# Transformer stack with cross-attention, mixture-of-experts and latent-attention layers

A Trainium2 kernel in raw Bass, and a series of changes to it. Each change is traced through the code, then its result is given.

The kernel keeps the activations of 4 batches of 512 tokens in `x` and runs cross-attention, expert and latent-attention stages over them. In the stages X0 and X3 the values and the output weight are multiplied per batch by `fold_values`, from the two buffers of `VBD_at` into PSUM, and the scalar engine copies the product into `VW`. `cross` then takes 16 tiles of 128 tokens through `skewed_loop`: scores and transposes on the tensor engine, shift, sums and update on the vector engine, exponentials and PSUM copies on the scalar engine, normalisation on GPSIMD. Each step carries a lag, on the tensor, vector and scalar engines steps 0 to 2 are unrolled, and step 3 is the first inside `Fori`. Counting semaphores order the engines, and several start with credits, such as 2 on `vw_ps` and 1 on `vw_sb`.

## The inputs

The reference program's inputs, by name, type and shape:

~~~text
x: float32 [4, 512, 128]
ctx_1024: float32 [4, 77, 128]
mask_BxSxS2_bk0: bool [4, 512, 77]
mask_Bx1x1xS2_bf1: bool [4, 1, 1, 77]
g_xattn: float32 [4]
g_ffn: float32 [4]
L0_xattn_Wq: float32 [128, 128]
L0_xattn_bq: float32 [128]
L0_xattn_Wk: float32 [128, 128]
L0_xattn_bk: float32 [128]
L0_xattn_Wv: float32 [128, 128]
L0_xattn_bv: float32 [128]
L0_xattn_Wo: float32 [128, 128]
L0_xattn_bo: float32 [128]
L0_ffn_router_w: float32 [128, 8]
L0_ffn_router_b: float32 [8]
L0_ffn_expert_w: float32 [8, 128, 128]
L0_ffn_expert_b: float32 [8, 128]
L1_xattn_Wq: float32 [128, 128]
L1_xattn_Wk: float32 [128, 128]
L1_xattn_Wv: float32 [128, 128]
L1_xattn_gq: float32 [128]
L1_xattn_bq: float32 [128]
L1_xattn_gk: float32 [128]
L1_xattn_bk: float32 [128]
L1_xattn_gv: float32 [128]
L1_xattn_bv: float32 [128]
L1_ffn_gate_w: float32 [8, 128]
L1_ffn_wg: float32 [8, 512, 128]
L1_ffn_bg: float32 [8, 512]
L1_ffn_wi: float32 [8, 512, 128]
L1_ffn_bi: float32 [8, 512]
L1_ffn_wo: float32 [8, 128, 512]
L1_ffn_bo: float32 [8, 128]
L2_xattn_Wq: float32 [128, 1024]
L2_xattn_bq: float32 [1024]
L2_xattn_Wk: float32 [128, 1024]
L2_xattn_bk: float32 [1024]
L2_xattn_Wv: float32 [128, 1024]
L2_xattn_bv: float32 [1024]
L2_xattn_Wo: float32 [1024, 128]
L2_xattn_bo: float32 [128]
L2_ffn_g1: float32 [128]
L2_ffn_Wq: float32 [128, 128]
L2_ffn_Wdkv: float32 [128, 64]
L2_ffn_Wuk: float32 [64, 128]
L2_ffn_Wuv: float32 [64, 128]
L2_ffn_Wo: float32 [128, 128]
L2_ffn_g2: float32 [128]
L2_ffn_gate_w: float32 [128, 8]
L2_ffn_w1: float32 [8, 128, 256]
L2_ffn_w2: float32 [8, 256, 128]
L3_xattn_w_q: float32 [128, 128]
L3_xattn_b_q: float32 [128]
L3_xattn_w_k: float32 [128, 128]
L3_xattn_b_k: float32 [128]
L3_xattn_w_v: float32 [128, 128]
L3_xattn_b_v: float32 [128]
L3_xattn_w_o: float32 [128, 128]
L3_xattn_b_o: float32 [128]
L3_ffn_Wp1: float32 [128, 128]
L3_ffn_bp1: float32 [128]
L3_ffn_Wp2: float32 [128, 8]
L3_ffn_bp2: float32 [8]
L3_ffn_W1: float32 [8, 128, 256]
L3_ffn_b1: float32 [8, 256]
L3_ffn_W2: float32 [8, 256, 128]
L3_ffn_b2: float32 [8, 128]
L3_ffn_Wo: float32 [128, 128]
L3_ffn_bo: float32 [128]
~~~

## The kernel

This version passes the check below. Parts that the changes do not touch are left out, as marked.

~~~python
import numpy as np
import concourse.bass as bass
from concourse import mybir
from contextlib import ExitStack
F32 = mybir.dt.float32
BF16 = mybir.dt.bfloat16
F16 = mybir.dt.float16
U8 = mybir.dt.uint8
ALU = mybir.AluOpType
ACT = mybir.ActivationFunctionType
AX = mybir.AxisListType
B, S, D = 4, 512, 128
KEYS = 77
H, HD = 16, 8
HD2 = 64
P = 128
TB = S // P
NT = B * TB
HK = H * KEYS
CK = B * KEYS
NC = -(-HK // P)
LAST = HK - (NC - 1) * P
E = 8
# ... lines 24 to 26 left out
LAT = 64
VE = HD + 1
PIECES = 3
PSCALE = 1024.0
BANK = 512
NEG = -3.0e38
SEL = HID2 + J2 + J2 * D + 1
TOP1, TOP2, TOP2N = 8, 19, 18
LN_EPS, RMS_EPS = 1e-5, 1e-6
X0, F0, X1, F1, X2, MLA, MOE, X3, F3 = range(9)
KV1 = 2
ROUNDS = {X0: 1, F0: 1, X1: 2, F1: 1, X2: 1, MLA: 2, MOE: 1, X3: 1, F3: 1}
TURNED = {X0: 1, F0: 1, X1: 2, F1: 1, X2: 1, MLA: 1, MOE: 1, X3: 1, F3: 1}
# ... lines 40 to 43 left out
X_NEW = {X0: NT, F0: B + NT, X1: NT, F1: B + NT * E, X2: NT, MLA: B, MOE: NT * E, X3: B + NT, F3: B}
XNEW0 = {s: 2 + sum(X_NEW[i] for i in range(s)) for s in range(10)}
LAYER = {X0: 0, X1: 1, X2: 2, X3: 3}
KV_PS0 = {X0: 0, X1: 2, X2: 3, X3: 3 + H}
KV_SB0 = {X0: 0, X2: 2, X3: 2 + H}
FOLD = {X0: 0, X1: 1, X3: 2}
UNIT0 = {F1: 0, MOE: B * E * J1}
BLOCKS = [(i, j) for i in range(TB) for j in range(i + 1)]
class Tile:
# ... lines 53 to 56 left out
    def slot(self, m):
        return self.k % m
def skewed_loop(eng, steps, total, unroll):
    deep = max(lag for _, lag in steps)
    turns = (total - deep) // unroll
    t = 0
    while t < total + deep:
        if t == deep and turns > 1:
            with eng.Fori(0, turns) as g:
                for i in range(unroll):
                    for f, lag in steps:
                        f(Tile(g, unroll, t + i - lag))
            t += turns * unroll
        else:
            for f, lag in steps:
                if 0 <= t - lag < total:
                    f(Tile(None, unroll, t - lag))
            t += 1
# ... lines 75 to 81 left out
GROUPS = {
    "a": [("ident", P), ("hm", H), ("desc", E), ("gates", 8), ("ctxT", CK),
          ("0wq", D), ("0wk", D), ("0wv", D), ("0wo", D), ("0b", 3), ("0bo", D)],
    "b": [("0we", E * D), ("0eb", D), ("0rw", E), ("0rb", E),
          ("1wq", D), ("1wkv", 2 * D), ("1gb", 6), ("1gw", E), ("1bo", D)],
    "c": [("2wqT", 8 * D), ("2wk", 8 * D), ("2wv", 8 * D), ("2wo", 8 * D), ("2b", 24), ("2bo", D), ("2cm", KEYS)],
    "d": [("mwq", D), ("mwd", LAT), ("mwuk", D), ("mwuv", D), ("mwo", D), ("mg", 2), ("mgw", E), ("mcm", P)],
    "e": [("3wq", D), ("3wk", D), ("3wv", D), ("3wo", D), ("3b", 3), ("3bo", D), ("rot", P),
          ("wp1", D), ("bp1", 1), ("wp2", E), ("bp2", E), ("3fwo", D), ("3fbo", D)],
}
PLACE = {}
WIDTH = {}
# ... lines 94 to 100 left out
PACKED = _at
def build(nc, x_in, packed, w_ffn1, w_moe, w_ffn3, rope, mask1, mask3, out):
    ctx = ExitStack()
    with ctx:
        def sb(name, shape, dt=F32):
            return ctx.enter_context(nc.sbuf_tensor(name, shape, dt))
        def sem(name):
            return ctx.enter_context(nc.semaphore(name))
        W = sb("W", [P, PACKED])
        def w(name, rows=P):
            a, n = PLACE[name]
            return W[0:rows, a:a + n]
        x = sb("x", [P, NT, D])
        FT = sb("FT", [P, B * S])
        xn_s = sb("xn_s", [P, TB, D])
# ... lines 116 to 119 left out
        KBD = sb("KBD", [P, B, HK])
        VW = sb("VW", [P, B, NC, D])
        VBD = sb("VBD", [P, HK])
        att = sb("att", [P, 4, HK])
        PT = sb("PT", [P, 2, NC, P])
        C = sb("C", [P, B * HK])
        U = sb("U", [P, 3 * E * HID1])
        mask_u8 = sb("mask_u8", [P, NT * KEYS], U8)
        mask3_u8 = sb("mask3_u8", [P, CK], U8)
        bo3 = sb("bo3", [P, D])
        identb = sb("identb", [P, P], BF16)
        cmaskb = sb("cmaskb", [P, HK], BF16)
        diagb = sb("diagb", [P, P], BF16)
        tg = sb("tg", [P, 8])
        stats = sb("stats", [P, NT, 6])
        mv = sb("mv", [P, NT, 2])
        ve = sb("ve", [P, NT])
        msq = sb("msq", [P, NT])
        rstd = sb("rstd", [P, NT])
        minus_half = sb("minus_half", [P, TB])
        mx = sb("mx", [P, 2, H])
        rs = sb("rs", [P, 2, H])
        ri = sb("ri", [P, 2, H])
        negm = sb("negm", [P, 2, TB])
        rec = sb("rec", [P, TB])
        o_sum = sb("o_sum", [P, TB, VE])
        w_all = sb("w_all", [P, NT, E])
        w_c = sb("w_c", [P, TB, E])
        G3 = sb("G3", [P, 6, B, E])
        hp_s = sb("hp_s", [P, B])
        m4 = sb("m4", [P, B, E])
        r_s = att[:, :, :].rearrange("p a n -> p (a n)")[:, 4096:4096 + S].rearrange("p (i d) -> p i d", d=D)
        att_flat = att[:, :, :].rearrange("p a n -> p (a n)")
        wT_s = att_flat[0:E, 2 * HK:2 * HK + B * S].rearrange("e (i p) -> e i p", p=P)
        wT_c = PT[0:E, 0, 0:TB, :]
        G = att[:, :, :].rearrange("p a n -> p (a n)")[:, 0:12 * NT * E].rearrange("p (k t e) -> p k t e", k=12, e=E)
        xn_at = (xn_s, PT[:, 1, 4:8, :])
        VBD_at = (VBD[:, :], att[:, 3, :])
        mask3_f = att[:, 1, 0:CK]
        kT_s = att[:, 0, 0:CK]
        vT_s = PT[:, 0, 0:4, :].rearrange("p c n -> p (c n)")[:, 0:CK]
        kA_s = att[:, 0, 2 * CK:3 * CK]
        kB_s = att[:, 0, 3 * CK:4 * CK]
        kT2 = att[:, 0:2, :].rearrange("p a n -> p (a n)").rearrange("p (c n) -> p c n", n=CK)
        vT2 = att[:, 2:4, :].rearrange("p a n -> p (a n)").rearrange("p (c n) -> p c n", n=CK)
        VWT = U[:, 4096:4096 + B * HK].rearrange("p (b n) -> p b n", b=B)
        y = U[:, 9100:9100 + NT * D].rearrange("p (t d) -> p t d", d=D)
        cosT = U[:, 11264:11264 + S]
        sinT = U[:, 11264 + S:11264 + 2 * S]
        WG1 = U[:, 0:E * HID1].rearrange("p (e n) -> p e n", e=E)
        WI1 = U[:, E * HID1:2 * E * HID1].rearrange("p (e n) -> p e n", e=E)
        WO1 = U[:, 2 * E * HID1:3 * E * HID1].rearrange("p (e j d) -> p e j d", e=E, d=D)
        bgi = sb("bgi", [P, 2, E, J1])
        W1M = U[:, 0:E * HID2].rearrange("p (e n) -> p e n", e=E)
        W2M = U[:, E * HID2:2 * E * HID2].rearrange("p (e j d) -> p e j d", e=E, d=D)
        W3F = U[:, 4096:4096 + E * SEL].rearrange("p (e n) -> p e n", e=E)
        mneg = C[:, 0:NT * KEYS].rearrange("p (t k) -> p t k", k=KEYS)
        KT = C[:, 0:B * S]
        VP = KBD[:, :, :].rearrange("p b n -> p (b n)")[:, 0:NT * H * PIECES * VE // 2].bitcast(BF16)\
            .rearrange("p (t h c d) -> p t h c d", h=H, c=PIECES, d=VE)
        v_rest = VBD[:, 0:S]
        PH = PT[:, :, :, :].rearrange("p a c n -> p (a c n)").bitcast(F16)\
            .rearrange("p (a l c n) -> p a l c n", a=2, l=2, n=P)
        rope_a, rope_b = PT[:, 0, 4:8, :].rearrange("p c n -> p (c n)"), PT[:, 1, 0:4, :].rearrange("p c n -> p (c n)")
        nb3 = C[:, 0:B * HK // 2].bitcast(BF16).rearrange("p (b n) -> p b n", b=B)
        qh = VBD[:, 0:2 * S].rearrange("p (a n) -> p a n", a=2)
        Pm = att[:, :, :].rearrange("p a n -> p (a n)")[:, 0:2 * TB * S].rearrange("p (a i n) -> p a i n", a=2, i=TB)
        o_s = C[:, B * S:2 * B * S].rearrange("p (t d) -> p t d", d=D)
        c_s = C[:, B * S:2 * B * S]
        R0 = 12 * NT * E
        sg = att_flat[:, R0:R0 + 2 * S].rearrange("p (a n) -> p a n", a=2)
        hh = att_flat[:, R0 + 2 * S:R0 + 4 * S].rearrange("p (a n) -> p a n", a=2)
        sel = att[:, 0:2, 0:SEL]
        wide = PT[:, :, 0:E, :]
        hsum = PT[:, :, E, :]
        ps = ctx.enter_context(nc.psum_tensor("ps", [P, 8, BANK], F32))
        flat = ps[:, :, :].rearrange("p b n -> p (b n)")
        ld = {g: sem(f"loaded_{g}") for g in list(GROUPS) + ["x", "f1", "bgi", "moe", "f3", "rope", "m1", "m3"]}
        consts = sem("consts")
# ... lines 199 to 209 left out
        kv_ps, kv_sb, kv_chain = sem("kv_ps"), sem("kv_sb"), sem("kv_chain")
        kbd, vbd, vw_ps, vw_sb, vw_bo = map(sem, ("kbd_done", "vbd_done", "vw_ps", "vw_sb", "vw_bo"))
        fold_ps, fold_act, fold_dve = sem("fold_ps"), sem("fold_act"), sem("fold_dve")
        staged, scores, scores_read, rowmax, shifted = map(sem, ("q_staged", "scores", "scores_read", "rowmax", "shifted"))
# ... lines 214 to 227 left out
        CREDITS = [(turned, 1), (turned_sb, 1), (vw_ps, 2), (vw_sb, 1), (e0_ps, 2), (e0_read, 2), (e0_summed, 2), (gated, 2), (down_ps, 2),
# ... lines 229 to 231 left out
        def tiles_before(s):
            return LAYER[s] * NT
        def wait(eng, sm, value):
            if isinstance(value, int) and value <= 0:
                return
            eng.wait_ge(sm, value)
        def fold_bank(s, b):
            return 3 if s in (X0, X3) and b >= 2 else 0
        def turn_bank(s, b):
            return 5 if s in (X0, F0, F1, MOE) and b % 2 == 1 else 7
        def tok(b, i, n=1):
            return bass.ds(b * TB + i, n)
# ... lines 244 to 292 left out
        def _(pe):
            mm = pe.matmul
            ident = w("ident")
            pe.wait_ge(ld["a"], 16)
            def turn(nth, rounds, rows=P, s=None, b=0):
                pe.wait_ge(s_xn, TB * rounds)
                two = s is not None and turn_bank(s, 1) != 7
                pe.wait_ge(turned_sb, nth if two else nth + 1)
                bank = 7 if s is None else turn_bank(s, b)
                for i in range(TB):
                    t = pe.transpose(ps[:, bank, i * rows:(i + 1) * rows], xn_at[nth % 2][0:rows, i, :],
                                     ident[0:rows, 0:rows])
                t.then_inc(turned, 1)
            def prepare(s, after):
                starts(pe, s)
                first = B if s == MLA else 0
                ahead = 1 if turn_bank(s, 1) != 7 else 0
                for b in range(B + ahead):
                    if b < B:
                        if b == 0 and ahead:
                            pe.wait_ge(turned_sb, TURN0[s] + 1)
                        turn(TURN0[s] + b, ROUND0[s] + first + b + 1, s=s, b=b)
                    if after is not None and b >= ahead:
                        after(b - ahead)
            def turned_copied(s, b):
                pe.wait_ge(turned_sb, TURN0[s] + b + 2)
            def route(s, b, weight):
                turned_copied(s, b)
                for i in range(TB):
                    t = mm(ps[:, 6, (b * TB + i) * E:(b * TB + i + 1) * E],
                           FT[:, (b * TB + i) * P:(b * TB + i + 1) * P], weight, start=True, stop=True)
                t.then_inc(router_ps, 1)
            def weighted_bias(n, rows):
                pe.wait_ge(w_ready, n + 1)
                for b in range(B):
                    for i in range(TB):
                        t = pe.transpose(ps[0:E, 2 + b, i * P:(i + 1) * P], w_all[:, b * TB + i, :], ident)
                    t.then_inc(wT_ps, 1)
                for b in range(B):
                    pe.wait_ge(wT_sb, n * B + b + 1)
                    for i in range(TB):
                        t = mm(ps[:, 2 + b, i * D:(i + 1) * D], wT_s[:, b * TB + i, :], rows, start=True, stop=True)
                    t.then_inc(wb_ps, 1)
            def fold_values(s, wo, b):
                n = FOLD[s] * B + b
                pe.wait_ge(vbd, n + 1)
                pe.wait_ge(vw_sb, n + 1)
                for c in range(NC):
                    m = P if c < NC - 1 else LAST
                    t = mm(ps[0:m, fold_bank(s, b) + c // 4, (c % 4) * D:(c % 4 + 1) * D], VBD_at[b % 2][:, c * P:c * P + m], wo,
                           start=True, stop=True)
                t.then_inc(vw_ps, 1)
            def keys_values(s):
                starts(pe, s)
                if s in (X0, X3):
                    l = LAYER[s]
                    pe.wait_ge(ld["a" if s == X0 else "e"], 16)
                    mm(ps[:, 0, 0:CK], w(f"{l}wk"), w("ctxT"), start=True, stop=True).then_inc(kv_ps, 1)
                    mm(ps[:, 1, 0:CK], w(f"{l}wv"), w("ctxT"), start=True, stop=True).then_inc(kv_ps, 1)
                    pe.wait_ge(kv_sb, KV_SB0[s] + 2)
                    if s == X3:
                        mm(ps[:, 2, 0:CK], w("rot"), kT_s, start=True, stop=True).then_inc(kv_ps, 1)
                        pe.wait_ge(kv_chain, 3)
                    fold_values(s, w(f"{l}wo"), 0)
                elif s == X1:
                    for b in range(B):
                        t = mm(ps[0:KEYS, b // 2, (b % 2) * 2 * D:(b % 2 + 1) * 2 * D],
                               w("ctxT")[:, b * KEYS:(b + 1) * KEYS], w("1wkv"), start=True, stop=True)
                    t.then_inc(kv_ps, 1)
                    for r in range(KV1):
                        turn(TURN0[X1] - KV1 + r, ROUND0[X1] - KV1 + r + 1, rows=KEYS)
                    fold_values(s, ident, 0)
                else:
                    pe.wait_ge(ld["c"], 16)
                    for u in range(H):
                        if u >= 6:
                            pe.wait_ge(kv_sb, KV_SB0[X2] + u - 5)
                        wt = w("2wk") if u % 2 == 0 else w("2wv")
                        c = u // 2
                        mm(ps[:, u % 6, 0:CK], wt[:, c * D:(c + 1) * D], w("ctxT"), start=True, stop=True)\
                            .then_inc(kv_ps, 1)
                    pe.wait_ge(kv_sb, KV_SB0[X2] + H)
                    for u in range(3 * H):
                        if u >= 6:
                            pe.wait_ge(fold_act if u % 2 == 0 else fold_dve, (u - 6) // 2 + 1)
                        h, k = divmod(u, 3)
                        c, r = h // 2, HD2 * (h % 2)
                        rows = slice(r, r + HD2)
                        lhs = (w("2wqT")[rows, c * D:(c + 1) * D],
                               w("2b")[rows, c:c + 1].to_broadcast([HD2, P]),
                               w("2wo")[rows, c * D:(c + 1) * D])[k]
                        rhs = (kT2, kT2, vT2)[k][rows, c, :]
                        mm(ps[:, u % 6, 0:CK], lhs, rhs, start=True, stop=True).then_inc(fold_ps, 1)
                    pe.wait_ge(fold_act, 3 * H // 2)
                    pe.wait_ge(fold_dve, 3 * H // 2)
                    for b in range(B):
                        if b >= 2:
                            pe.wait_ge(fold_act, 3 * H // 2 + b - 1)
                        for c in range(NC):
                            m = P if c < NC - 1 else LAST
                            k = 3 * (b % 2) + c // 4
                            t = pe.transpose(ps[0:m, k, (c % 4) * D:(c % 4 + 1) * D], VWT[:, b, c * P:c * P + m],
                                             ident)
                        t.then_inc(fold_ps, 1)
            def cross(s):
                n0 = tiles_before(s)
                def score(t):
                    pe.wait_ge(staged, t.n + n0 + 1)
                    if s in (X1, X2):
                        pe.wait_ge(scores_read, t.n + (LAYER[s] - 1) * NT + 1)
                    else:
                        pe.wait_ge(shifted, t.n + n0 + 1)
                    causal = s == X2 and t.k % TB == 0
                    for c in range(3):
                        a, z = c * BANK, min((c + 1) * BANK, HK)
                        m = mm(flat[:, a:z], qs[:, t.slot(2), :], batch(KBD, t.group)[:, a:z],
                               start=True, stop=not (causal or s == X3))
                        if causal:
                            m = mm(flat[:, a:z], identb[:, :], cmaskb[:, a:z], start=False, stop=True)
                        if s == X3:
                            m = mm(flat[:, a:z], identb[:, :], batch(nb3, t.group)[:, a:z], start=False, stop=True)
                    m.then_inc(scores, 1)
                def turn_probs(t):
                    pe.wait_ge(probs, t.n + n0 + 3)
                    if isinstance(t.n, int) and t.n == 0 and s in (X0, X3):
                        pe.wait_ge(vw_sb, (FOLD[s] + 1) * B + 1)
                    for k in range(3):
                        pe.wait_ge(probsT, t.n * 3 + 3 * n0 + k + 1)
                        for c in range(4 * k, min(4 * k + 4, NC)):
                            m = P if c < NC - 1 else LAST
                            q = pe.transpose(ps[0:m, 3 + k, (c % 4) * P:(c % 4 + 1) * P],
                                             att[:, 2 + t.slot(2), c * P:c * P + m], ident)
                        q.then_inc(probsT_ps, 1)
                    if isinstance(t.n, int) and t.n == 0 and s in (X0, X3):
                        pe.wait_ge(vw_bo, {X0: 1, X3: 3}[s])
                def late_fold(t):
                    if s in (X0, X3) and isinstance(t.n, int) and t.n + 2 < B:
                        fold_values(s, w(f"{LAYER[s]}wo"), t.n + 2)
                def product(t):
                    pe.wait_ge(x_new, t.n + XNEW0[s] + (B if s == X3 else 0) - 1)
                    for k in range(3):
                        pe.wait_ge(probsT, t.n * 3 + 3 * n0 + k + 4)
                        for c in range(4 * k, min(4 * k + 4, NC)):
                            m = P if c < NC - 1 else LAST
                            q = mm(ps[:, 6 + t.slot(2), 0:D], PT[0:m, t.slot(2), c, :],
                                   batch(VW, t.group)[0:m, c * D:(c + 1) * D], start=(c == 0), stop=(c == NC - 1))
                    q.then_inc(attn_out, 1)
                if s != X2:
                    pe.wait_ge(kbd, FOLD[s] + 1)
                if s == X1:
                    pe.wait_ge(vw_sb, (FOLD[s] + 1) * B + 1)
                elif s == X2:
                    pe.wait_ge(vw_bo, 2)
                else:
                    pe.wait_ge(vw_sb, FOLD[s] * B + 3)
                if s == X2:
                    pe.wait_ge(bf_done, 3)
                if s == X3:
                    pe.wait_ge(nb_set, 1)
                skewed_loop(pe, [(score, 0), (late_fold, 0), (product, 3), (turn_probs, 2)], NT, TB)
            def experts(s, J, wg, wi, wo):
                units = E * J
                u0 = UNIT0[s]
                bias = 1 if s == F1 else 0
                per = E * TB + bias
                x0 = XNEW0[s]
                pe.wait_ge(x_new, x0)
                def chunk(c):
                    def up(u):
                        e, j = divmod(u, J)
                        if s == F1:
                            pe.wait_ge(gated, c * units + u0 + u + 1)
                        else:
                            pe.wait_ge(silu, c * units + u0 + u - 1)
                        t = mm(ps[:, u % 2, :], wg[:, e, j * P:(j + 1) * P], FT[:, cols(c)], start=True, stop=True)
                        if wi is not None:
                            t = mm(ps[:, 2 + u % 2, :], wi[:, e, j * P:(j + 1) * P], FT[:, cols(c)],
                                   start=True, stop=True)
                        t.then_inc(up_ps, 1)
                    def down(u):
                        e, j = divmod(u, J)
                        if s == F1:
                            pe.wait_ge(gated, c * units + u0 + u + 3)
                        else:
                            pe.wait_ge(silu, c * units + u0 + u + 1)
                        if j == 0:
                            pe.wait_ge(x_new, c * per + (bias if e >= 2 else 0) + (e - 1) * TB + x0)
                        for i in range(TB):
                            t = mm(ps[:, 4 + e % 2, i * D:(i + 1) * D], hh[:, u % 2, i * P:(i + 1) * P], wo[:, e, j, :],
                                   start=(j == 0 and i == 0), stop=(j == J - 1 and i == TB - 1))
                        t.then_inc(down_ps, 1)
                    up(0)
                    for u in range(1, units):
                        up(u)
                        if s == F1 and u == 1:
                            pe.wait_ge(scratch_w, c + 1)
                            for i in range(TB):
                                t = pe.transpose(ps[0:E, 6, i * P:(i + 1) * P], w_c[:, i, :], ident)
                            t.then_inc(wT_ps, 1)
                        down(u - 1)
                        if s == F1 and u == 2:
                            pe.wait_ge(wT_sb, c + B + 1)
                            for i in range(TB):
                                t = mm(ps[:, 7, i * D:(i + 1) * D], wT_c[:, i, :], w("1bo", E), start=True, stop=True)
                            t.then_inc(wb_ps, 1)
                    down(units - 1)
                with pe.Fori(0, B) as c:
                    chunk(c)
            keys_values(X0)
            def q0(b):
                turned_copied(X0, b)
                mm(ps[:, 6, :], w("0wq"), xnT_s[:, :], start=True, stop=True).then_inc(q_ps, 1)
            prepare(X0, q0)
            fold_values(X0, w("0wo"), 1)
            cross(X0)
            pe.wait_ge(ld["b"], 16)
            prepare(F0, lambda b: route(F0, b, w("0rw")))
            weighted_bias(0, w("0eb", E))
            def experts0(t):
                pe.wait_ge(e0_staged, t.n + 1)
                pe.wait_ge(e0_read, t.n + 1)
                for c in range(2):
                    m = mm(ps[:, 6 * t.slot(2) + c, :], qs[:, t.slot(2), :], w("0we")[:, c * BANK:(c + 1) * BANK],
                           start=True, stop=True)
                m.then_inc(e0_ps, 1)
            skewed_loop(pe, [(experts0, 0)], NT, TB)
            keys_values(X1)
            def q1(b):
                turned_copied(X1, b)
                for i in range(TB):
                    t = mm(ps[:, 3 + b, i * D:(i + 1) * D], xnT_s[:, i * P:(i + 1) * P], w("1wq"), start=True, stop=True)
                t.then_inc(q_ps, 1)
            prepare(X1, q1)
            for b in range(1, B):
                fold_values(X1, ident, b)
            for b in range(B):
                turn(TURN0[X1] + B + b, ROUND0[X1] + B + b + 1)
            cross(X1)
            prepare(F1, lambda b: route(F1, b, w("1gw")))
            pe.wait_ge(ld["f1"], 16)
            experts(F1, J1, WG1, WI1, WO1)
            keys_values(X2)
            prepare(X2, None)
            cross(X2)
            pe.wait_ge(ld["d"], 16)
            def latents(b):
                turned_copied(MLA, b)
                mm(ps[:, 6, :], w("mwq"), xnT_s[:, :], start=True, stop=True).then_inc(mla_ps, 1)
                mm(ps[0:LAT, 5, :], w("mwd"), xnT_s[:, :], start=True, stop=True).then_inc(mla_ps, 1)
# ... lines 542 to 556 left out
            pe.wait_ge(bf_done, 3)
            def score(t):
                n = t.n
                b, _ = batch_and_head(t)
                pe.wait_ge(head_q, n + 1)
                for i in range(TB):
# ... lines 563 to 565 left out
                    mm(ps[:, i, 0:z], qh[:, t.slot(2), i * P:(i + 1) * P], KT[:, bass.ds(b * S, z)], start=False, stop=True,
                       skip_group_check=True).then_inc(m_scores, 1)
            def turn_probs(t):
                n = t.n
                for k in range(3):
                    pe.wait_ge(m_probsT, n * 3 + k + 1)
                    for c in range(4 * k, min(4 * k + 4, len(BLOCKS))):
# ... lines 573 to 575 left out
                        q = pe.transpose(ps[:, 4 + k, (c % 4) * P:(c % 4 + 1) * P],
                                         Pm[:, t.slot(2), i, j * P:(j + 1) * P], ident)
                    q.then_inc(m_probsT_ps, 1)
            def weigh(t):
# ... lines 580 to 582 left out
                for c, (i, j) in enumerate(BLOCKS):
                    if c % 4 == 0:
                        pe.wait_ge(m_probsT, n * 3 + c // 4 + 4)
                    for half in range(2):
                        q = mm(ps[:, 7, i * PIECES * VE:(i + 1) * PIECES * VE], PH[:, t.slot(2), half, c, :],
                               values_of(b, j, h), start=(j == 0 and half == 0), stop=(j == i and half == 1))
                q.then_inc(m_attn, 1)
            skewed_loop(pe, [(score, 0), (turn_probs, 1), (weigh, 2)], B * H, 2)
            pe.wait_ge(m_normed, B * H + 1)
            for b in range(B):
                for i in range(TB):
                    t = pe.transpose(ps[:, b, i * P:(i + 1) * P], o_s[:, b * TB + i, :], ident)
                t.then_inc(ot_ps, 1)
            for b in range(B):
# ... lines 597 to 641 left out
        def _(act):
# ... lines 643 to 655 left out
            def copy_vw(b, k0):
# ... lines 657 to 660 left out
                return go(vw[0:LAST, 9 * D:10 * D], ps[0:LAST, k0 + 2, D:2 * D], ACT.Copy)
            def fold_values(s, b):
                n = b + FOLD[s] * B
                act.wait_ge(vw_ps, n + 3)
                copy_vw(b, fold_bank(s, b)).then_inc(vw_sb, 1)
            def keys_values(s):
                starts(act, s)
                if s in (X0, X3):
                    b_ = w(f"{LAYER[s]}b")
                    act.wait_ge(ld["a" if s == X0 else "e"], 16)
                    act.wait_ge(kv_ps, KV_PS0[s] + 1)
                    go(kT_s, ps[:, 0, 0:CK], ACT.Identity, bias=b_[:, 1:2]).then_inc(kv_sb, 1)
                    act.wait_ge(kv_ps, KV_PS0[s] + 2)
                    go(vT_s, ps[:, 1, 0:CK], ACT.Identity, bias=b_[:, 2:3]).then_inc(kv_sb, 1)
                    fold_values(s, 0)
                elif s == X1:
                    act.wait_ge(ld["b"], 16)
                    gb = w("1gb")
                    for r, dst in enumerate((kT_s, vT_s)):
                        act.wait_ge(turned, TURN0[X1] - KV1 + r + 2)
                        go(dst, ps[:, 7, 0:CK], ACT.Identity, scale=gb[:, 2 + 2 * r:3 + 2 * r],
                           bias=gb[:, 3 + 2 * r:4 + 2 * r]).then_inc(turned_sb, 1)
                    fold_values(s, 0)
                else:
                    act.wait_ge(ld["c"], 16)
                    for u in range(H):
                        c = u // 2
                        act.wait_ge(kv_ps, KV_PS0[X2] + u + 1)
                        k = 8 if u % 2 == 0 else 16
                        go((kT2 if u % 2 == 0 else vT2)[:, c, :], ps[:, u % 6, 0:CK], ACT.Identity,
                           bias=w("2b")[:, k + c:k + c + 1]).then_inc(kv_sb, 1)
                    for u in range(0, 3 * H, 2):
                        act.wait_ge(fold_ps, u + 1)
                        go(folded(u), ps[:, u % 6, 0:CK].rearrange("p (b k) -> p b k", k=KEYS), ACT.Copy)\
                            .then_inc(fold_act, 1)
                    for b in range(B):
                        act.wait_ge(fold_ps, 3 * H + b + 1)
                        copy_vw(b, 3 * (b % 2)).then_inc(fold_act, 1)
            def cross(s, scale):
                n0 = tiles_before(s)
                def stage(t):
                    act.wait_ge(scores, t.n + n0 + 1)
                    go(qs[:, t.slot(2), :], FT[:, bass.ds(t.n * P, P)], ACT.Copy).then_inc(staged, 1)
                def exponent(t):
                    act.wait_ge(shifted, t.n + n0 + 2)
                    act.wait_ge(probsT_ps, t.n * 3 + 3 * n0 + 3)
                    go(att[:, 2 + t.slot(2), :], att[:, t.slot(2), :], ACT.Exp, scale=scale).then_inc(expd, 1)
                def evacuate(t):
                    act.wait_ge(attn_out, t.n + n0 + 1)
                    for k in range(3):
                        act.wait_ge(probsT_ps, t.n * 3 + 3 * n0 + k + 7)
                        if k < 2:
                            go(PT[:, t.slot(2), 4 * k:4 * k + 4, :].rearrange("p c n -> p (c n)"), ps[:, 3 + k, :],
                               ACT.Copy).then_inc(probsT, 1)
                        else:
                            go(PT[:, t.slot(2), 8, :], ps[:, 5, 0:P], ACT.Copy)
                            go(PT[0:LAST, t.slot(2), 9, :], ps[0:LAST, 5, P:2 * P], ACT.Copy).then_inc(probsT, 1)
                def late_fold(t):
                    if s in (X0, X3) and isinstance(t.n, int) and t.n + 2 < B:
                        fold_values(s, t.n + 2)
                skewed_loop(act, [(stage, 0), (evacuate, 3), (exponent, 1), (late_fold, 0)], NT, TB)
# ... lines 722 to 852 left out
        def _(pool):
# ... lines 854 to 879 left out
            def cross(s):
                n0 = tiles_before(s)
                def normalize(t):
                    pool.wait_ge(recip, t.n + n0 + 1)
                    p = heads(att[:, 2 + t.slot(2), :])
                    tt(p, p, over_keys(ri[:, t.slot(2), :]), ALU.mult).then_inc(probs, 1)
                skewed_loop(pool, [(normalize, 0)], NT, TB)
# ... lines 887 to 889 left out
            pool.wait_ge(ld["m1"], 16)
            pool.tensor_scalar(C[:, 0:NT * KEYS], mask_u8[:, :], 1.0e9, -1.0e9, ALU.mult, ALU.add).then_inc(mneg_set, 1)
            roots(F0)
            values_and_roots(X1)
# ... lines 894 to 923 left out
        def _(dve):
# ... lines 925 to 979 left out
            def add_output_bias(s):
                if s == X2:
                    dve.wait_ge(fold_act, 3 * H // 2 + B)
                else:
                    dve.wait_ge(vw_sb, (FOLD[s] + 1) * B + 1)
                tt(VW[:, :, 0, :], VW[:, :, 0, :], w(f"{LAYER[s]}bo").unsqueeze(1).to_broadcast([P, B, D]), ALU.add)\
                    .then_inc(vw_bo, 1)
            def cross(s):
                n0 = tiles_before(s)
                def shift(t):
                    a = heads(att[:, t.slot(2), :])
                    dve.wait_ge(scores, t.n + n0 + 3)
                    dve.wait_ge(expd, t.n + n0 + 1)
                    src = heads(flat[:, 0:HK])
                    if s == X1:
                        m = mneg[:, bass.ds(t.n, 1), :].to_broadcast([P, H, KEYS])
                        stt(a, src, HD ** -0.5, m, ALU.mult, ALU.add).then_inc(scores_read, 1)
                    if s == X2:
                        tt(att[:, t.slot(2), :], flat[:, 0:HK], batch(C[:, :].rearrange("p (b n) -> p b n", b=B), t.group), ALU.add)\
                            .then_inc(scores_read, 1)
                    if s in (X1, X2):
                        src = a
                        dve.wait_ge(scores_read, t.n + (LAYER[s] - 1) * NT + 2)
                    v.tensor_reduce(mx[:, t.slot(2), :], src, AX.X, ALU.max).then_inc(rowmax, 1)
                    dve.wait_ge(rowmax, t.n + n0 + 1)
                    tt(a, src, over_keys(mx[:, t.slot(2), :]), ALU.subtract).then_inc(shifted, 1)
                def total(t):
                    dve.wait_ge(expd, t.n + n0 + 3)
                    v.tensor_reduce(rs[:, t.slot(2), :], heads(att[:, 2 + t.slot(2), :]), AX.X, ALU.add)\
                        .then_inc(rowsum, 1)
                    dve.wait_ge(rowsum, t.n + n0 + 1)
                    dve.wait_ge(probs, t.n + n0 + 1)
                    v.reciprocal(ri[:, t.slot(2), :], rs[:, t.slot(2), :]).then_inc(recip, 1)
                def update(t):
                    dve.wait_ge(attn_out, t.n + n0 + 3)
                    xt = x[:, bass.ds(t.n, 1), :].rearrange("p t d -> p (t d)")
                    stt(xt, ps[:, 6 + t.slot(2), 0:D], tg[:, LAYER[s]:LAYER[s] + 1], xt, ALU.mult, ALU.add)\
                        .then_inc(x_new, 1)
                def late_bias(t):
                    if s in (X0, X3) and isinstance(t.n, int) and t.n == 1:
                        add_output_bias(s)
                skewed_loop(dve, [(shift, 0), (total, 1), (late_bias, 0), (update, 3)], NT, TB)
            def gate(s, n, base, tanh):
                c = Chain(dve, gate_chain, base)
                g = lambda k: G[:, k, :, :]
                one = lambda k: G[:, 3, :, k:k + 1]
                wide_ = lambda a: a.to_broadcast([P, NT, E])
                desc = w("desc").unsqueeze(1).to_broadcast([P, NT, E])
                lg = ps[:, 6, 0:NT * E].rearrange("p (i e) -> p i e", e=E)
                dve.wait_ge(router_ps, (n + 1) * B)
                def first_largest(src, k, m, m2):
                    c.link(v.tensor_reduce(one(m), src, AX.X, ALU.max))
                    c.link(tt(g(k), src, wide_(one(m)), ALU.subtract))
                    c.link(stt(g(k + 1), g(k), 0.0, desc, ALU.is_ge, ALU.mult))
                    c.link(v.tensor_reduce(one(m2), g(k + 1), AX.X, ALU.max))
                    c.link(tt(g(k + 1), g(k + 1), wide_(one(m2)), ALU.is_equal))
                    return g(k + 1)
                if s == F0:
                    c.link(tt(g(0), lg, w("0rb").unsqueeze(1).to_broadcast([P, NT, E]), ALU.add))
                    c.link(v.tensor_reduce(one(0), g(0), AX.X, ALU.max))
                    c.link(tt(g(1), g(0), wide_(one(0)), ALU.subtract))
                    c.link(stt(g(5), g(1), 0.0, desc, ALU.is_ge, ALU.mult))
                    c.link(v.tensor_reduce(one(1), g(5), AX.X, ALU.max))
                    c.link(tt(g(5), g(5), wide_(one(1)), ALU.is_equal))
                    dve.wait_ge(exp_gate, n + 1)
                    c.link(v.tensor_reduce(one(2), g(2), AX.X, ALU.add))
                    c.link(v.reciprocal(one(3), one(2)))
                    stt(w_all[:, :, :], g(5), tanh, wide_(one(3)), ALU.mult, ALU.mult).then_inc(w_ready, 1)
                    dve.wait_ge(w_ready, n + 1)
                    assert c.k == TOP1, c.k
                    return
                c.link(v.tensor_copy(g(0), lg))
                oh1 = first_largest(g(0), 4, 0, 1)
                c.link(stt(g(6), oh1, NEG, g(0), ALU.mult, ALU.add))
                c.link(v.tensor_reduce(one(2), g(6), AX.X, ALU.max))
                c.link(tt(g(7), g(6), wide_(one(2)), ALU.subtract))
                c.link(stt(g(8), g(7), 0.0, desc, ALU.is_ge, ALU.mult))
                c.link(v.tensor_reduce(one(3), g(8), AX.X, ALU.max))
                c.link(tt(G[:, 10, :, 0:1], one(2), one(0), ALU.subtract))
                c.link(tt(g(8), g(8), wide_(one(3)), ALU.is_equal))
                dve.wait_ge(exp_gate, n + 1)
                ex = G[:, 11, :, 0:1]
                c.link(ts(one(4), ex, 1.0, None, ALU.add))
                c.link(v.reciprocal(one(5), one(4)))
                if tanh is not None:
                    c.link(ts(one(5), one(5), tanh, None, ALU.mult))
                c.link(tt(one(6), ex, one(5), ALU.mult))
                c.link(tt(g(7), oh1, wide_(one(5)), ALU.mult))
                c.link(tt(g(8), g(8), wide_(one(6)), ALU.mult))
                tt(w_all[:, :, :], g(7), g(8), ALU.add).then_inc(w_ready, 1)
                dve.wait_ge(w_ready, n + 1)
                assert c.k == (TOP2 if s == F1 else TOP2N), c.k
# ... lines 1072 to 1076 left out
            def experts(s, J, acc):
                units = E * J
                u0 = UNIT0[s]
                bias = 1 if s == F1 else 0
                per = E * TB + bias
                x0 = XNEW0[s]
                w0 = 0 if s == F1 else B
                dve.wait_ge(w_ready, 3 if s == MOE else 2)
                with dve.Fori(0, B) as c:
                    dve.wait_ge(x_new, c * per + x0)
                    v.tensor_copy(w_c[:, :, :], w_all[:, tok(c, 0, TB), :]).then_inc(scratch_w, 1)
                    dve.wait_ge(scratch_w, c + w0 + 1)
                    def gate_unit(u):
                        e, j = divmod(u, J)
                        dve.wait_ge(silu, c * units + u0 + u + 1)
                        dve.wait_ge(down_ps, c * units + u0 + u + 1)
                        stt(hh[:, u % 2, :], ps[:, 2 + u % 2, :], bgi[:, 1, e, j:j + 1], sg[:, u % 2, :],
                            ALU.add, ALU.mult).then_inc(gated, 1)
                    def add_expert(e):
                        dve.wait_ge(down_ps, c * units + u0 + (e + 1) * J + 2)
                        if s == F1 and e == 0:
                            dve.wait_ge(wb_ps, c + B + 1)
                            xb = x[:, tok(c, 0, TB), :]
                            tt(xb, xb, ps[:, 7, :].rearrange("p (i d) -> p i d", d=D), ALU.add).then_inc(x_new, 1)
                        if e + bias >= 1:
                            dve.wait_ge(x_new, c * per + bias + e * TB + x0)
                        for i in range(TB):
                            a = row(acc, c, i)
                            stt(a, ps[:, 4 + e % 2, i * D:(i + 1) * D], w_c[:, i, e:e + 1], a, ALU.mult, ALU.add)\
                                .then_inc(x_new, 1)
                    for e in range(E):
                        for j in range(J):
                            if s == F1:
                                gate_unit(e * J + j)
                            if j == 0 and e > 0:
                                add_expert(e - 1)
                    add_expert(E - 1)
            dve.wait_ge(ld["a"], 16)
            v.tensor_copy(identb[:, :], w("ident")).then_inc(bf_done, 1)
            dve.wait_ge(ld["x"], 16)
            norm_x(X0)
# ... lines 1118 to 1169 left out
            for u in range(1, 3 * H, 2):
                dve.wait_ge(fold_ps, u + 1)
                v.tensor_copy(folded(u), ps[:, u % 6, 0:CK].rearrange("p (b k) -> p b k", k=KEYS)).then_inc(fold_dve, 1)
            dve.wait_ge(ld["d"], 16)
            v.tensor_copy(heads(cmaskb[:, :]), w("2cm").unsqueeze(1).to_broadcast([P, H, KEYS])).then_inc(bf_done, 1)
# ... lines 1175 to 1253 left out
            for b in range(B):
                dve.wait_ge(rot_ps, b + 1)
                c.link(tt(rope_a, FT[:, cols(b)], cosT, ALU.mult))
                c.link(tt(rope_b, ps[:, 3 + b % 3, :], sinT, ALU.mult))
                tt(FT[:, cols(b)], rope_a, rope_b, ALU.add).then_inc(roped, 1)
                dve.wait_ge(roped, b + 1)
            cross(X3)
# ... lines 1261 to 1314 left out
def _pack(i):
# ... lines 1316 to 1324 left out
    v = {
        "ident": ident,
        "hm": (np.arange(P)[:, None] // HD == np.arange(H)[None, :]).astype(f),
        "desc": np.tile(np.arange(E, 0, -1, dtype=f), (P, 1)),
# ... lines 1329 to 1354 left out
def _rope():
# ... lines 1356 to 1358 left out
    theta = np.tile(np.repeat(theta, 2, axis=1), (1, H)).T
    return np.ascontiguousarray(np.concatenate([np.cos(theta), np.sin(theta)], 1).astype(f))
def kernel(**inputs):
# ... lines 1362 to 1387 left out
    args = {k: nc.dram_tensor(k, a.shape, mybir.dt.from_np(a.dtype), kind="ExternalInput").ap()
            for k, a in arrays.items()}
    out = nc.dram_tensor("out_x", (B * S, D), F32, kind="ExternalOutput").ap()
# ... lines 1391 to 1395 left out
~~~

## The check

Each version is built for the chip and then run in the instruction-level simulator with its race detector on. The run must end, and the outputs must be finite and agree with the reference within bounds. A version can fail by a data race (a PSUM bank conflict among them), a semaphore race, a deadlock, NaN or inf, wrong values, a read of memory that it has not written, or a refusal by the build. The simulator fills memory that was never written with NaN and refuses most reads of bytes that still belong to an earlier tile.

## Change 1, to the kernel above

~~~diff
--- before.py
+++ after.py
@@ -154,10 +154,10 @@
         wT_c = PT[0:E, 0, 0:TB, :]
         G = att[:, :, :].rearrange("p a n -> p (a n)")[:, 0:12 * NT * E].rearrange("p (k t e) -> p k t e", k=12, e=E)
         xn_at = (xn_s, PT[:, 1, 4:8, :])
-        VBD_at = (VBD[:, :], att[:, 3, :])
+        VBD_at = (VBD[:, :], att[:, 2, :])
         mask3_f = att[:, 1, 0:CK]
         kT_s = att[:, 0, 0:CK]
-        vT_s = PT[:, 0, 0:4, :].rearrange("p c n -> p (c n)")[:, 0:CK]
+        vT_s = att[:, 0, CK:2 * CK]
         kA_s = att[:, 0, 2 * CK:3 * CK]
         kB_s = att[:, 0, 3 * CK:4 * CK]
         kT2 = att[:, 0:2, :].rearrange("p a n -> p (a n)").rearrange("p (c n) -> p c n", n=CK)
@@ -180,7 +180,7 @@
         v_rest = VBD[:, 0:S]
         PH = PT[:, :, :, :].rearrange("p a c n -> p (a c n)").bitcast(F16)\
             .rearrange("p (a l c n) -> p a l c n", a=2, l=2, n=P)
-        rope_a, rope_b = PT[:, 0, 4:8, :].rearrange("p c n -> p (c n)"), PT[:, 1, 0:4, :].rearrange("p c n -> p (c n)")
+        rope_a, rope_b = PT[:, 0, 0:4, :].rearrange("p c n -> p (c n)"), PT[:, 1, 0:4, :].rearrange("p c n -> p (c n)")
         nb3 = C[:, 0:B * HK // 2].bitcast(BF16).rearrange("p (b n) -> p b n", b=B)
         qh = VBD[:, 0:2 * S].rearrange("p (a n) -> p a n", a=2)
         Pm = att[:, :, :].rearrange("p a n -> p (a n)")[:, 0:2 * TB * S].rearrange("p (a i n) -> p a i n", a=2, i=TB)
@@ -429,6 +429,8 @@
                     if s in (X0, X3) and isinstance(t.n, int) and t.n + 2 < B:
                         fold_values(s, w(f"{LAYER[s]}wo"), t.n + 2)
                 def product(t):
+                    if isinstance(t.n, int) and t.n == 0 and s in (X0, X3):
+                        pe.wait_ge(vw_bo, {X0: 1, X3: 3}[s])
                     pe.wait_ge(x_new, t.n + XNEW0[s] + (B if s == X3 else 0) - 1)
                     for k in range(3):
                         pe.wait_ge(probsT, t.n * 3 + 3 * n0 + k + 4)
@@ -1018,7 +1020,7 @@
                 def late_bias(t):
                     if s in (X0, X3) and isinstance(t.n, int) and t.n == 1:
                         add_output_bias(s)
-                skewed_loop(dve, [(shift, 0), (total, 1), (late_bias, 0), (update, 3)], NT, TB)
+                skewed_loop(dve, [(shift, 0), (total, 1), (late_bias, 1), (update, 3)], NT, TB)
             def gate(s, n, base, tanh):
                 c = Chain(dve, gate_chain, base)
                 g = lambda k: G[:, k, :, :]
~~~

The change moves VBD_at[1] to att[:, 2, :], vT_s into att[:, 0, :] and rope_a to PT[:, 0, 0:4, :], adds a vw_bo wait in product, and gives late_bias lag 1. Two things are to be checked: whether vT_s is read for the last time before shift overwrites att[:, 0, :], and whether the fold of batch 3 reads VBD_at[1] before the first exponent writes att[:, 2, :].

In X0 the scalar engine writes the values of all 4 batches into `vT_s`, now `att[:, 0, CK:2 * CK]`. `VBD_at` has two buffers, so batch 2's block, made from those values, refills `VBD_at[0]` after batch 0's fold. Its report, `vbd` 3, is awaited in the `fold_values` that `late_fold` issues for tile 0, behind `score` of tile 0. Ahead of that score, `pe.wait_ge(vw_sb, FOLD[s] * B + 3)` covers only the copies of batches 0 and 1.

`shift` of tile 0 waits on `scores`, `expd` and its own `rowmax`, so that score releases it. Its subtract writes all 1232 columns of `att[:, 0, :]`, and nothing there follows the read of batch 2's values.

The second place is open too. `exponent` of tile 0 and `score` of tile 1 both wait for `shifted` 2, and batch 3's fold comes behind that score, so the exponent can overwrite `att[:, 2, :]` under the fold. That exponent itself waits for tile 0's subtract, so the race on `att[:, 0, :]` comes first.

Verdict: it fails with a data race.

Result: the version failed with a data race.

~~~text
RaceCondition: Single-core race (core 0)
WRITE(att) without proper synchronization with prior op READ(att) which is Pool instruction #13, but this WRITE is only synchronized with Pool instructions through #12.
Prior Instruction I-5537 :  PL TensorTensor wait:S[vw_ps]>=3 out=[dt.float32@VBD_set:[[1232, 128], [1, 1232]]] in=[dt.float32@att_set+462:[[4928, 128], [0, 16], [1, 77]], dt.float32@W_set+128:[[9016, 128], [1, 16], [0, 77]]] op=AluOpType.mult  update:S[vbd_done]++1
Current Instruction I-5894 : DVE TensorTensor wait:S[rowmax]>=1 out=[dt.float32@att_set:[[4928, 128], [1, 1232]]] in=[dt.float32@ps_set:[[4096, 128], [1, 1232]], dt.float32@mx_set:[[32, 128], [1, 16], [0, 77]]] op=AluOpType.subtract  update:S[shifted]++1
~~~

## Change 2, to the kernel above

~~~diff
--- before.py
+++ after.py
@@ -423,8 +423,6 @@
                             q = pe.transpose(ps[0:m, 3 + k, (c % 4) * P:(c % 4 + 1) * P],
                                              att[:, 2 + t.slot(2), c * P:c * P + m], ident)
                         q.then_inc(probsT_ps, 1)
-                    if isinstance(t.n, int) and t.n == 0 and s in (X0, X3):
-                        pe.wait_ge(vw_bo, {X0: 1, X3: 3}[s])
                 def late_fold(t):
                     if s in (X0, X3) and isinstance(t.n, int) and t.n + 2 < B:
                         fold_values(s, w(f"{LAYER[s]}wo"), t.n + 2)
~~~

The change removes the tensor engine's wait on vw_bo at the end of the first turn_probs in X0 and X3. Two things are to be checked: whether the waits that remain before the first product order it after add_output_bias has written VW, and whether the vw_sb wait left in turn_probs still covers the copies of all four batches into VW.

On the vector engine, step 1 runs `shift` of tile 1, `total` of tile 0, then `add_output_bias`; step 2 begins with `shift` of tile 2. On the tensor engine, step 3 runs `score` of tile 3 and then the first `product`. That score waits for `shifted` 4 in X0, which over a credit of 1 is the subtract of tile 2.

Between the add and that subtract lie a `tensor_reduce` and a wait on its `rowmax`. The vector queue is strict FIFO and the subtract's increment fires on its completion, so `VW` is written when `shifted` reaches 4. `VW` is the moving operand of `product`, and the skill's page "PSUM — Partial Sum Buffer" has matmuls start in program order, so the product follows the score. X3 adds 48 to both sides.

`turn_probs` of tile 0, at step 2, waits for `vw_sb` 5 in X0 and 13 in X3. With a credit of 1 and 4 copies for each of X0, X1 and X3, that is every copy, ahead of step 3.

Verdict: it passes the check.

Result: the version passed the check.

## Change 3, to the kernel above

~~~diff
--- before.py
+++ after.py
@@ -339,7 +339,7 @@
                 pe.wait_ge(vw_sb, n + 1)
                 for c in range(NC):
                     m = P if c < NC - 1 else LAST
-                    t = mm(ps[0:m, fold_bank(s, b) + c // 4, (c % 4) * D:(c % 4 + 1) * D], VBD_at[b % 2][:, c * P:c * P + m], wo,
+                    t = mm(ps[0:m, c // 4, (c % 4) * D:(c % 4 + 1) * D], VBD_at[b % 2][:, c * P:c * P + m], wo,
                            start=True, stop=True)
                 t.then_inc(vw_ps, 1)
             def keys_values(s):
@@ -353,7 +353,8 @@
                     if s == X3:
                         mm(ps[:, 2, 0:CK], w("rot"), kT_s, start=True, stop=True).then_inc(kv_ps, 1)
                         pe.wait_ge(kv_chain, 3)
-                    fold_values(s, w(f"{l}wo"), 0)
+                    for b in range(2):
+                        fold_values(s, w(f"{l}wo"), b)
                 elif s == X1:
                     for b in range(B):
                         t = mm(ps[0:KEYS, b // 2, (b % 2) * 2 * D:(b % 2 + 1) * 2 * D],
@@ -361,7 +362,8 @@
                     t.then_inc(kv_ps, 1)
                     for r in range(KV1):
                         turn(TURN0[X1] - KV1 + r, ROUND0[X1] - KV1 + r + 1, rows=KEYS)
-                    fold_values(s, ident, 0)
+                    for b in range(2):
+                        fold_values(s, ident, b)
                 else:
                     pe.wait_ge(ld["c"], 16)
                     for u in range(H):
~~~

The change makes the tensor engine's fold_values write from bank 0 for every batch, and makes keys_values fold batches 0 and 1 in X0, X1 and X3. Two things are to be checked: whether each batch is folded once, so that vw_ps counts what the scalar engine waits for, and whether the banks written are those that copy_vw reads and that score leaves free.

In X0, `keys_values` now folds batches 0 and 1, and `fold_values(X0, w("0wo"), 1)` still stands after `prepare(X0, q0)`. Batch 1 is folded twice. Over its credit of 2, `vw_ps` reaches 4 after the first pair.

Batches 1 and 3 share `VBD_at[1]`, which is `att[:, 3, :]`. The first fold of batch 1 is the one read that block owes, so its count frees the buffer for batch 3's block. The second fold waits for `vbd` 2 and `vw_sb` 2, which cover block 1 and the copy of batch 0. It waits for nothing about block 3, `vbd` 4, so its matmuls read `att[:, 3, :]` unordered against that write. The extra increment also lets `vw_ps` reach the 5 awaited for batch 2 before batch 2 is folded.

The banks fail as well: `copy_vw` takes batches 2 and 3 from `fold_bank` 3, while the folds write banks 0 to 2, where `score` puts its 1232 columns. Those folds are issued inside `cross`, behind the repeated fold, so the race on `att` is met first.

Verdict: it fails with a data race.

Result: the version failed with a data race.

~~~text
RaceCondition: Single-core race (core 0)
READ(att) without proper synchronization with prior op WRITE(att) which is Pool instruction #14, but this READ is only synchronized with Pool instructions through #12.
Prior Instruction I-5575 :  PL TensorTensor wait:S[vw_ps]>=4 out=[dt.float32@att_set+3696:[[4928, 128], [1, 1232]]] in=[dt.float32@PT_set+231:[[2560, 128], [0, 16], [1, 77]], dt.float32@W_set+128:[[9016, 128], [1, 16], [0, 77]]] op=AluOpType.mult  update:S[vbd_done]++1
Current Instruction I-167 :  PE Matmult wait:S[vw_sb]>=2 out=[dt.float32@ps_set:[[4096, 128], [1, 128]]] in=[dt.float32@W_set+852:[[9016, 128], [1, 128]], dt.float32@att_set+3696:[[4928, 128], [1, 128]]] start_tensor_calc=True stop_tensor_calc=True tile_size=(128, 128) tile_position=(0, 0) 
~~~

## Change 4, to the kernel above

~~~diff
--- before.py
+++ after.py
@@ -1018,7 +1018,7 @@
                 def late_bias(t):
                     if s in (X0, X3) and isinstance(t.n, int) and t.n == 1:
                         add_output_bias(s)
-                skewed_loop(dve, [(shift, 0), (total, 1), (late_bias, 0), (update, 3)], NT, TB)
+                skewed_loop(dve, [(shift, 0), (total, 1), (late_bias, 1), (update, 3)], NT, TB)
             def gate(s, n, base, tanh):
                 c = Chain(dve, gate_chain, base)
                 g = lambda k: G[:, k, :, :]
~~~

The change gives late_bias lag 1 in the vector engine's cross loop, so add_output_bias runs one step later, after shift of tile 2 and total of tile 1. Two things are to be checked: whether shift and total can finish without the turn_probs that waits on vw_bo, and whether the first product still reads VW only after add_output_bias has written it.

At step 2 the tensor engine issues `score` of tile 2 and then `turn_probs` of tile 0, whose `vw_bo` wait follows its transposes. The vector engine runs `shift` of tile 2, `total` of tile 1, then the add. `shift` needs that score and `exponent` of tile 0, both ahead of the wait.

`total` needs `exponent` of tile 1, which awaits `shifted` 3 and `probsT_ps` 6. `evacuate` takes the first transpose as count 7, so 6 is credit. The `probs` 2 that `total` awaits is credit too, since `turn_probs` takes tile 0 as 3. The add itself awaits `vw_sb` 5, raised by batch 3's copy; that fold and copy are issued at step 1. No link needs anything behind the `vw_bo` wait, so there is no circle.

The first `product` is issued at step 3, behind the wait for `vw_bo` 1 in X0 and 3 in X3. The add carries that increment, X0, X2 and X3 contributing one each. The moving operand `VW` is therefore read after the add in both stages.

Verdict: it passes the check.

Result: the version passed the check.

## Change 5, on top of change 4

~~~diff
--- before.py
+++ after.py
@@ -154,10 +154,10 @@
         wT_c = PT[0:E, 0, 0:TB, :]
         G = att[:, :, :].rearrange("p a n -> p (a n)")[:, 0:12 * NT * E].rearrange("p (k t e) -> p k t e", k=12, e=E)
         xn_at = (xn_s, PT[:, 1, 4:8, :])
-        VBD_at = (VBD[:, :], att[:, 3, :])
+        VBD_at = (VBD[:, :], att[:, 2, :])
         mask3_f = att[:, 1, 0:CK]
         kT_s = att[:, 0, 0:CK]
-        vT_s = PT[:, 0, 0:4, :].rearrange("p c n -> p (c n)")[:, 0:CK]
+        vT_s = att[:, 0, CK:2 * CK]
         kA_s = att[:, 0, 2 * CK:3 * CK]
         kB_s = att[:, 0, 3 * CK:4 * CK]
         kT2 = att[:, 0:2, :].rearrange("p a n -> p (a n)").rearrange("p (c n) -> p c n", n=CK)
@@ -180,7 +180,7 @@
         v_rest = VBD[:, 0:S]
         PH = PT[:, :, :, :].rearrange("p a c n -> p (a c n)").bitcast(F16)\
             .rearrange("p (a l c n) -> p a l c n", a=2, l=2, n=P)
-        rope_a, rope_b = PT[:, 0, 4:8, :].rearrange("p c n -> p (c n)"), PT[:, 1, 0:4, :].rearrange("p c n -> p (c n)")
+        rope_a, rope_b = PT[:, 0, 0:4, :].rearrange("p c n -> p (c n)"), PT[:, 1, 0:4, :].rearrange("p c n -> p (c n)")
         nb3 = C[:, 0:B * HK // 2].bitcast(BF16).rearrange("p (b n) -> p b n", b=B)
         qh = VBD[:, 0:2 * S].rearrange("p (a n) -> p a n", a=2)
         Pm = att[:, :, :].rearrange("p a n -> p (a n)")[:, 0:2 * TB * S].rearrange("p (a i n) -> p a i n", a=2, i=TB)
@@ -423,12 +423,12 @@
                             q = pe.transpose(ps[0:m, 3 + k, (c % 4) * P:(c % 4 + 1) * P],
                                              att[:, 2 + t.slot(2), c * P:c * P + m], ident)
                         q.then_inc(probsT_ps, 1)
-                    if isinstance(t.n, int) and t.n == 0 and s in (X0, X3):
-                        pe.wait_ge(vw_bo, {X0: 1, X3: 3}[s])
                 def late_fold(t):
                     if s in (X0, X3) and isinstance(t.n, int) and t.n + 2 < B:
                         fold_values(s, w(f"{LAYER[s]}wo"), t.n + 2)
                 def product(t):
+                    if isinstance(t.n, int) and t.n == 0 and s in (X0, X3):
+                        pe.wait_ge(vw_bo, {X0: 1, X3: 3}[s])
                     pe.wait_ge(x_new, t.n + XNEW0[s] + (B if s == X3 else 0) - 1)
                     for k in range(3):
                         pe.wait_ge(probsT, t.n * 3 + 3 * n0 + k + 4)
~~~

The change moves VBD_at[1] to att[:, 2, :], vT_s into att[:, 0, :] and rope_a to PT[:, 0, 0:4, :], and moves the vw_bo wait from turn_probs to product. Two things are to be checked: whether the fold of batch 3 finishes reading VBD_at[1] before the first exponent writes att[:, 2, :], and whether every read of vT_s precedes the first shift's write to att[:, 0, :].

`exponent` of tile 0 writes `att[:, 2, :]`, now `VBD_at[1]`. On the scalar engine step 1 runs that exponent before the `late_fold` that waits for batch 3's fold, `vw_ps` 6. The exponent waits for `shifted` 2; the tensor engine's `score` of tile 1 waits for the same count, and batch 3's fold follows that score. Nothing orders the fold's read before the write, but the exponent cannot start until tile 0's subtract is done.

That subtract covers `att[:, 0, :]`, and `vT_s` is now columns 308 to 615 of it. Batch 2's block is made from `vT_s` into `VBD_at[0]` and reported by `vbd` 3. The tensor engine awaits that count in `late_fold`, behind `score` of tile 0. `shift` of tile 0 needs only that score, `expd` and `rowmax`, so its write is unordered against batch 2's read and races first.

A further fault comes later: the first `product` is built at step 3 inside `Fori`, where `isinstance(t.n, int)` fails, so its `vw_bo` wait is never emitted.

Verdict: it fails with a data race.

Result: the version failed with a data race.

~~~text
RaceCondition: Single-core race (core 0)
WRITE(att) without proper synchronization with prior op READ(att) which is Pool instruction #13, but this WRITE is only synchronized with Pool instructions through #12.
Prior Instruction I-5535 :  PL TensorTensor wait:S[vw_ps]>=3 out=[dt.float32@VBD_set:[[1232, 128], [1, 1232]]] in=[dt.float32@att_set+462:[[4928, 128], [0, 16], [1, 77]], dt.float32@W_set+128:[[9016, 128], [1, 16], [0, 77]]] op=AluOpType.mult  update:S[vbd_done]++1
Current Instruction I-5892 : DVE TensorTensor wait:S[rowmax]>=1 out=[dt.float32@att_set:[[4928, 128], [1, 1232]]] in=[dt.float32@ps_set:[[4096, 128], [1, 1232]], dt.float32@mx_set:[[32, 128], [1, 16], [0, 77]]] op=AluOpType.subtract  update:S[shifted]++1
~~~

## Change 6, on top of change 4

~~~diff
--- before.py
+++ after.py
@@ -423,8 +423,6 @@
                             q = pe.transpose(ps[0:m, 3 + k, (c % 4) * P:(c % 4 + 1) * P],
                                              att[:, 2 + t.slot(2), c * P:c * P + m], ident)
                         q.then_inc(probsT_ps, 1)
-                    if isinstance(t.n, int) and t.n == 0 and s in (X0, X3):
-                        pe.wait_ge(vw_bo, {X0: 1, X3: 3}[s])
                 def late_fold(t):
                     if s in (X0, X3) and isinstance(t.n, int) and t.n + 2 < B:
                         fold_values(s, w(f"{LAYER[s]}wo"), t.n + 2)
~~~

The change removes the tensor engine's wait on vw_bo at the end of the first turn_probs in X0 and X3, where late_bias already has lag 1. Two things are to be checked: whether the shifted wait in score of tile 3 places add_output_bias before the first product, and whether the probsT and x_new waits in product order its read of VW after that write.

In the version it starts from, the vector engine's step 2 runs `shift` of tile 2, `total` of tile 1, then `add_output_bias`. The tensor engine's step 3 runs `score` of tile 3, which in X0 waits for `shifted` 4: the credit of 1 and the shifts of tiles 0, 1 and 2. The third of these is issued before the add, so this wait is met with the add still to come.

In X0 the first `product` waits for `x_new` `XNEW0[s] - 1`, which is 1, due before any update. It waits for `probsT` 4 to 6, which `evacuate` of tile 0 raises after `turn_probs` of tile 0. That follows `normalize` of tile 0 and so `total` of tile 0, at vector step 1. The `vw_sb` 5 in `turn_probs` is the same event that releases the add.

Every chain ends before `add_output_bias`. The product reads chunk 0 of `VW` for its batch, the add writes `VW[:, :, 0, :]`, and no semaphore separates the two.

Verdict: it fails with a data race.

Result: the version failed with a data race.

~~~text
RaceCondition: Single-core race (core 0)
WRITE(VW) without proper synchronization with prior op READ(VW) which is PE instruction #85, but this WRITE is only synchronized with PE instructions through #71.
Prior Instruction I-267 :  PE Matmult out=[dt.float32@ps_set+3072:[[4096, 128], [1, 128]]] in=[dt.float32@VW_set:R[PE_tmp_265][[5120, 128], [1, 128]], dt.float32@PT_set:[[2560, 128], [1, 128]]] start_tensor_calc=True stop_tensor_calc=False tile_size=(128, 128) tile_position=(0, 0) 
Current Instruction I-5914 : DVE TensorTensor wait:S[vw_sb]>=5 out=[dt.float32@VW_set:[[5120, 128], [1280, 4], [1, 128]]] in=[dt.float32@VW_set:[[5120, 128], [1280, 4], [1, 128]], dt.float32@W_set+983:[[9016, 128], [0, 4], [1, 128]]] op=AluOpType.add  update:S[vw_bo]++1
~~~

## Change 7, to the kernel above

~~~diff
--- before.py
+++ after.py
@@ -449,7 +449,7 @@
                     pe.wait_ge(bf_done, 3)
                 if s == X3:
                     pe.wait_ge(nb_set, 1)
-                skewed_loop(pe, [(score, 0), (late_fold, 0), (product, 3), (turn_probs, 2)], NT, TB)
+                skewed_loop(pe, [(score, 0), (product, 3), (turn_probs, 2)], NT, TB)
             def experts(s, J, wg, wi, wo):
                 units = E * J
                 u0 = UNIT0[s]
@@ -503,7 +503,8 @@
                 turned_copied(X0, b)
                 mm(ps[:, 6, :], w("0wq"), xnT_s[:, :], start=True, stop=True).then_inc(q_ps, 1)
             prepare(X0, q0)
-            fold_values(X0, w("0wo"), 1)
+            for b in range(2, B):
+                fold_values(X0, w("0wo"), b)
             cross(X0)
             pe.wait_ge(ld["b"], 16)
             prepare(F0, lambda b: route(F0, b, w("0rw")))
@@ -523,7 +524,7 @@
                     t = mm(ps[:, 3 + b, i * D:(i + 1) * D], xnT_s[:, i * P:(i + 1) * P], w("1wq"), start=True, stop=True)
                 t.then_inc(q_ps, 1)
             prepare(X1, q1)
-            for b in range(1, B):
+            for b in range(2, B):
                 fold_values(X1, ident, b)
             for b in range(B):
                 turn(TURN0[X1] + B + b, ROUND0[X1] + B + b + 1)
~~~

The change drops late_fold from the tensor engine's cross loop, folds batches 2 and 3 before cross(X0) where batch 1 was folded, and starts X1's later folds at batch 2. Two things are to be checked: whether every batch of X0, X1 and X3 still gets one fold_values on that engine, and whether the vw_sb and vw_ps waits of the two engines can all be met.

In X0 the tensor engine folds batch 0 in `keys_values`, then batches 2 and 3 before `cross(X0)`. No call names batch 1. In X1 the later loop starts at 2, so batch 1 is missing there too, and X3 loses batches 2 and 3 with `late_fold`. X0 comes first in program order.

Now the counts. `vw_ps` has a credit of 2 and one increment from batch 0's fold, so it stands at 3. The scalar engine's `fold_values(s, 0)` waits for 3, copies, and brings `vw_sb` from its credit of 1 to 2. The next tensor fold is batch 2, n = 2, and after its `vbd` wait it needs `pe.wait_ge(vw_sb, n + 1)`, which is 3.

A second increment of `vw_sb` comes from a scalar fold with n of at least 1, and `act.wait_ge(vw_ps, n + 3)` then asks for at least 4. Only another tensor fold raises `vw_ps` to 4, and it stands behind the wait for `vw_sb` 3. Each engine waits for the other, at 2 of 3 and 3 of 4.

Verdict: it deadlocks.

Result: the version deadlocked.

~~~text
DeadlockException: Deadlock detected!
simulate(): machine quiescent with 45 timeline(s) still parked — deadlock:
  core 0 I-155: parked on DeviceAcquire { device: Engine { engine: PE, component: WAIT_STAGE }, role: OTHER, parts: DeviceParts { mask: 65535, mode: 0 } }
  core 0 I-155: parked on SemWait { wait: SyncWait { sync_type: semaphore, id: 146, ant_name: Some("vw_sb"), wait_mode: sem_ge_imm, wait_value: Some(3), wait_reg: None }, receive_overhead_ns: 29 }
  core 0 I-156: parked on DeviceAcquire { device: Engine { engine: PE, component: WAIT_STAGE }, role: OTHER, parts: DeviceParts { mask: 65535, mode: 0 } }
  core 0 I-157: parked on DeviceAcquire { device: Engine { engine: PE, component: WAIT_STAGE }, role: OTHER, parts: DeviceParts { mask: 65535, mode: 0 } }
[cut]
~~~
